# Longer score lead, and a separate later preparation schedule for the phases whose input arrives late

A Trainium2 kernel in raw Bass, reviewed for correctness before it was run.

## The reference

~~~python
import numpy as np
import jax
import jax.numpy as jnp
def _softmax(x, axis=-1):
    return jax.nn.softmax(x, axis=axis)
def _gelu(x):
    return jax.nn.gelu(x, approximate=True)
def _silu(x):
    return jax.nn.silu(x)
def _sigmoid(x):
    return jax.nn.sigmoid(x)
def _layernorm(x, axis=-1, eps=1e-05):
    m = jnp.mean(x, axis=axis, keepdims=True)
    v = jnp.var(x, axis=axis, keepdims=True)
    return (x - m) / jnp.sqrt(v + eps)
def _scatter_add(tgt, idx, src, axis=0):
    return tgt.at[idx].add(src)
def _segment_sum(src, seg, n):
    return jax.ops.segment_sum(src, seg, n)
kernel_name = 'mk_hybrid_d1_jaxref_r4_7b71c8'
def setup_inputs(seed: int=0):
    np.random.seed(seed)
    _w = jnp.asarray
    def _L0_attn_a_setup():
        import jax, jax.numpy as jnp
        import numpy as np
        EMBED = 256
        HEADS = 16
        HEAD_DIM = EMBED // HEADS
        key = jax.random.key(seed)
        k1, k2, k3, k4, k5 = jax.random.split(key, 5)
        scale = 1.0 / np.sqrt(EMBED)
        return {'x': jax.random.normal(k1, (4, 512, EMBED), dtype=jnp.float32), 'qkv_w': jax.random.uniform(k2, (3 * EMBED, EMBED), minval=-scale, maxval=scale, dtype=jnp.float32), 'qkv_b': jax.random.uniform(k3, (3 * EMBED,), minval=-scale, maxval=scale, dtype=jnp.float32), 'out_w': jax.random.uniform(k4, (EMBED, EMBED), minval=-scale, maxval=scale, dtype=jnp.float32), 'out_b': jax.random.uniform(k5, (EMBED,), minval=-scale, maxval=scale, dtype=jnp.float32)}
    _L0_attn_a_in = _L0_attn_a_setup()
    def _L0_attn_b_setup():
        import jax, jax.numpy as jnp
        import numpy as np
        D_MODEL = 256
        NUM_HEADS = 16
        D_K = D_MODEL // NUM_HEADS
        MAX_SEQ_LEN = 1024
        THETA = 10000.0
        def _rope_tables(seq_len):
            pos = jnp.arange(seq_len, dtype=jnp.float32)
            pair = jnp.arange(D_K // 2, dtype=jnp.float32)
            rates = THETA ** (-(2.0 * pair) / D_K)
            angles = pos[:, None] * rates[None, :]
            return (jnp.cos(angles), jnp.sin(angles))
        def _apply_rope(x, cos, sin):
            x_even = x[..., 0::2]
            x_odd = x[..., 1::2]
            r_even = x_even * cos - x_odd * sin
            r_odd = x_even * sin + x_odd * cos
            out = jnp.stack([r_even, r_odd], axis=-1)
            return out.reshape(x.shape)
        key = jax.random.key(seed)
        ks = jax.random.split(key, 5)
        x = jax.random.normal(ks[0], (1, 1024, D_MODEL), dtype=jnp.float32)
        Wq = jax.random.truncated_normal(ks[1], -2.0, 2.0, (D_MODEL, D_MODEL), dtype=jnp.float32) * D_MODEL ** (-0.5)
        Wk = jax.random.truncated_normal(ks[2], -2.0, 2.0, (D_MODEL, D_MODEL), dtype=jnp.float32) * D_MODEL ** (-0.5)
        Wv = jax.random.truncated_normal(ks[3], -2.0, 2.0, (D_MODEL, D_MODEL), dtype=jnp.float32) * D_MODEL ** (-0.5)
        Wo = jax.random.truncated_normal(ks[4], -2.0, 2.0, (D_MODEL, D_MODEL), dtype=jnp.float32) * D_MODEL ** (-0.5)
        return {'x': x, 'Wq': Wq, 'Wk': Wk, 'Wv': Wv, 'Wo': Wo}
    _L0_attn_b_in = _L0_attn_b_setup()
    def _L0_ffn_setup():
        import jax, jax.numpy as jnp
        import numpy as np
        D_MODEL = 256
        DEPTH = 8
        M = 2 ** DEPTH
        N_INTERNAL = M - 1
        B, T = (8, 1024)
        def _leaf_probs(gate):
            BT = gate.shape[0]
            lp = jnp.ones((BT, M), dtype=gate.dtype)
            for level in range(DEPTH):
                n = 2 ** level
                half = M // (2 * n)
                g = gate[:, n - 1:2 * n - 1]
                f = jnp.stack([1.0 - g, g], axis=-1)
                f = jnp.broadcast_to(f[..., None], (BT, n, 2, half))
                lp = lp * f.reshape(BT, M)
            return lp
        key = jax.random.key(seed)
        ks = jax.random.split(key, 7)
        x = jax.random.normal(ks[0], (B, T, D_MODEL), dtype=jnp.float32)
        Wq = jax.random.normal(ks[1], (D_MODEL, D_MODEL), dtype=jnp.float32) * 0.02
        routers = jax.random.normal(ks[2], (N_INTERNAL, D_MODEL), dtype=jnp.float32) * 0.02
        leaf_keys = jax.random.normal(ks[3], (M, D_MODEL), dtype=jnp.float32) * 0.02
        leaf_values = jax.random.normal(ks[4], (M, D_MODEL), dtype=jnp.float32) * 0.02
        Wout_w = jax.random.normal(ks[5], (D_MODEL, D_MODEL), dtype=jnp.float32) * 0.02
        Wout_b = jax.random.normal(ks[6], (D_MODEL,), dtype=jnp.float32) * 0.02
        return {'x': x, 'Wq': Wq, 'routers': routers, 'leaf_keys': leaf_keys, 'leaf_values': leaf_values, 'Wout_w': Wout_w, 'Wout_b': Wout_b}
    _L0_ffn_in = _L0_ffn_setup()
    _d = {'L0_attn_a_x': _L0_attn_a_in['x'], 'L0_attn_a_qkv_w': _L0_attn_a_in['qkv_w'], 'L0_attn_a_qkv_b': _L0_attn_a_in['qkv_b'], 'L0_attn_a_out_w': _L0_attn_a_in['out_w'], 'L0_attn_a_out_b': _L0_attn_a_in['out_b'], 'L0_attn_b_Wq': _L0_attn_b_in['Wq'], 'L0_attn_b_Wk': _L0_attn_b_in['Wk'], 'L0_attn_b_Wv': _L0_attn_b_in['Wv'], 'L0_attn_b_Wo': _L0_attn_b_in['Wo'], 'L0_ffn_Wq': _L0_ffn_in['Wq'], 'L0_ffn_routers': _L0_ffn_in['routers'], 'L0_ffn_leaf_keys': _L0_ffn_in['leaf_keys'], 'L0_ffn_leaf_values': _L0_ffn_in['leaf_values'], 'L0_ffn_Wout_w': _L0_ffn_in['Wout_w'], 'L0_ffn_Wout_b': _L0_ffn_in['Wout_b']}
    _x0 = _d['L0_attn_a_x']
    _d['L0_attn_a_x'] = jax.random.normal(jax.random.fold_in(jax.random.key(seed), 1), (8, 512, 256), dtype=_x0.dtype)
    del _x0
    return _d
def reference(L0_attn_a_x, L0_attn_a_qkv_w, L0_attn_a_qkv_b, L0_attn_a_out_w, L0_attn_a_out_b, L0_attn_b_Wq, L0_attn_b_Wk, L0_attn_b_Wv, L0_attn_b_Wo, L0_ffn_Wq, L0_ffn_routers, L0_ffn_leaf_keys, L0_ffn_leaf_values, L0_ffn_Wout_w, L0_ffn_Wout_b):
    def _L0_attn_a_ref(x, qkv_w, qkv_b, out_w, out_b):
        import jax, jax.numpy as jnp
        import numpy as np
        EMBED = 256
        HEADS = 16
        HEAD_DIM = EMBED // HEADS
        b, n, _ = x.shape
        qkv = (jnp.einsum('bne,fe->bnf', x, qkv_w) + qkv_b).reshape(b, n, 3, HEADS, HEAD_DIM)
        q, k, v = (qkv[:, :, 0], qkv[:, :, 1], qkv[:, :, 2])
        scores = jnp.einsum('bnhd,bmhd->bhnm', q, k) / jnp.sqrt(jnp.float32(HEAD_DIM))
        attn = jax.nn.softmax(scores, axis=-1)
        out = jnp.einsum('bhnm,bmhd->bnhd', attn, v).reshape(b, n, EMBED)
        return jnp.einsum('bne,fe->bnf', out, out_w) + out_b
    def _L0_attn_b_ref(x, Wq, Wk, Wv, Wo):
        import jax, jax.numpy as jnp
        import numpy as np
        D_MODEL = 256
        NUM_HEADS = 16
        D_K = D_MODEL // NUM_HEADS
        MAX_SEQ_LEN = 1024
        THETA = 10000.0
        def _rope_tables(seq_len):
            pos = jnp.arange(seq_len, dtype=jnp.float32)
            pair = jnp.arange(D_K // 2, dtype=jnp.float32)
            rates = THETA ** (-(2.0 * pair) / D_K)
            angles = pos[:, None] * rates[None, :]
            return (jnp.cos(angles), jnp.sin(angles))
        def _apply_rope(x, cos, sin):
            x_even = x[..., 0::2]
            x_odd = x[..., 1::2]
            r_even = x_even * cos - x_odd * sin
            r_odd = x_even * sin + x_odd * cos
            out = jnp.stack([r_even, r_odd], axis=-1)
            return out.reshape(x.shape)
        b, s, _ = x.shape
        def split_heads(t):
            return t.reshape(b, s, NUM_HEADS, D_K).transpose(0, 2, 1, 3)
        q = split_heads(x @ Wq.T)
        k = split_heads(x @ Wk.T)
        v = split_heads(x @ Wv.T)
        cos, sin = _rope_tables(s)
        q = _apply_rope(q, cos, sin)
        k = _apply_rope(k, cos, sin)
        scores = jnp.einsum('bhqd,bhkd->bhqk', q, k) / jnp.sqrt(jnp.float32(D_K))
        causal = jnp.tril(jnp.ones((s, s), dtype=bool))
        scores = jnp.where(causal, scores, jnp.float32(-1000000000.0))
        probs = jax.nn.softmax(scores, axis=-1)
        attn = jnp.einsum('bhqk,bhkd->bhqd', probs, v)
        attn = attn.transpose(0, 2, 1, 3).reshape(b, s, D_MODEL)
        return attn @ Wo.T
    def _L0_ffn_ref(x, Wq, routers, leaf_keys, leaf_values, Wout_w, Wout_b):
        import jax, jax.numpy as jnp
        import numpy as np
        D_MODEL = 256
        DEPTH = 8
        M = 2 ** DEPTH
        N_INTERNAL = M - 1
        B, T = (8, 1024)
        def _leaf_probs(gate):
            BT = gate.shape[0]
            lp = jnp.ones((BT, M), dtype=gate.dtype)
            for level in range(DEPTH):
                n = 2 ** level
                half = M // (2 * n)
                g = gate[:, n - 1:2 * n - 1]
                f = jnp.stack([1.0 - g, g], axis=-1)
                f = jnp.broadcast_to(f[..., None], (BT, n, 2, half))
                lp = lp * f.reshape(BT, M)
            return lp
        Bv, Tv, d = x.shape
        q = jnp.einsum('btd,ed->bte', x, Wq)
        q_flat = q.reshape(Bv * Tv, d)
        gate = jax.nn.sigmoid(q_flat @ routers.T)
        leaf_prob = _leaf_probs(gate)
        ret = (leaf_prob @ leaf_values).reshape(Bv, Tv, d)
        return jnp.einsum('btd,ed->bte', ret, Wout_w) + Wout_b
    x = L0_attn_a_x
    x = x + _L0_attn_a_ref(_layernorm(x, axis=-1), L0_attn_a_qkv_w, L0_attn_a_qkv_b, L0_attn_a_out_w, L0_attn_a_out_b)
    x = x + _L0_ffn_ref(_layernorm(x, axis=-1), L0_ffn_Wq, L0_ffn_routers, L0_ffn_leaf_keys, L0_ffn_leaf_values, L0_ffn_Wout_w, L0_ffn_Wout_b)
    x = x + _L0_attn_b_ref(_layernorm(x, axis=-1), L0_attn_b_Wq, L0_attn_b_Wk, L0_attn_b_Wv, L0_attn_b_Wo)
    x = x + _L0_ffn_ref(_layernorm(x, axis=-1), L0_ffn_Wq, L0_ffn_routers, L0_ffn_leaf_keys, L0_ffn_leaf_values, L0_ffn_Wout_w, L0_ffn_Wout_b)
    return x
_drawn_inputs = setup_inputs
def setup_inputs(seed=0):
    import zlib
    import numpy as np
    out = dict(_drawn_inputs(seed))
    spreads = {}
    factors = {'L0_ffn_Wq': 8.0, 'L0_ffn_routers': 8.0, 'L0_ffn_leaf_values': 8.0, 'L0_ffn_Wout_w': 8.0}
    for name, (base, spread) in spreads.items():
        noise = np.random.default_rng([zlib.crc32(name.encode()), seed]).standard_normal(out[name].shape)
        drawn = base * np.exp(spread * noise) if base else spread * noise
        out[name] = jnp.asarray(drawn.astype(out[name].dtype))
    for name, factor in factors.items():
        out[name] = (out[name] * factor).astype(out[name].dtype)
    return out
~~~

## The kernel before

This version passed the check below.

Parts that the change does not touch are left out, as marked.

~~~python
from contextlib import ExitStack
import numpy as np
import concourse.bass as bass
from concourse import mybir
F32 = mybir.dt.float32
BF16 = mybir.dt.bfloat16
ALU = mybir.AluOpType
ACT = mybir.ActivationFunctionType
AX_X = mybir.AxisListType.X
P = 128
BATCH, T, D = 8, 512, 256
HEADS = 16
DH = D // HEADS
PAIRS = DH // 2
TILES = T // P
KC = D // P
LEVELS = 8
LEAVES = 2 ** LEVELS
NODES = LEAVES - 1
EPS = 1e-5
THETA = 10000.0
SCALE = float(DH) ** -0.5
MASKED = -1e30
DMA = 16
GROUP = 4
GROUPS = HEADS // GROUP
COLS = 32
BLOCKS = P // COLS
VALUE = DH + 1
QUERY_PARTS = (0, 0, 0, 1, 1, 2)
KEY_PARTS = (0, 1, 2, 0, 1, 0)
SPLITS = len(QUERY_PARTS)
SPLIT_ROWS = SPLITS * DH
SHIFT_ROW = SPLIT_ROWS
STACK_ROWS = SPLIT_ROWS + 1
STEPS = GROUPS * TILES
SLOTS = STEPS * GROUP
GROUP_SLOTS = SLOTS // GROUPS
LEAD = 24
SHIFT_LAG = 2
MIX_LAG = 8
OUT_LAG = MIX_LAG + 1
TURN_LAG = MIX_LAG + 5
RING = 4
SCORE_BANKS = 3
PHASES = 2 * BATCH
AHEAD = 3
FINISH = (
    ("bias_input", 0, (), 1), ("bias_input", 1, (), 3),
    ("turn_attended", 0, (13,), 14), ("turn_attended", 1, (14,), 15),
    ("project_out", 0, (18, 19), 20), ("moments", 0, (), 21),
    ("project_out", 1, (21, 22), 23), ("moments", 1, (), 23), ("spread", 0, (), 24),
    ("normalize", 0, (), 27), ("normalize", 1, (), 28),
    ("turn_normed", 0, (30,), 31), ("turn_normed", 1, (31,), 32),
    ("gates", 0, (35, 37), 38), ("gates", 1, (38, 39), 40),
    ("leaves", 0, (), 42), ("leaves", 1, (), 43), ("leaves", 2, (), 44), ("leaves", 3, (), 45), ("leaves", 4, (), 46),
    ("turn_leaves", 0, (49,), 50), ("turn_leaves", 1, (53,), 54),
    ("mix", 0, (58, 59), 60), ("mix", 1, (61, 62), 63),
)
PREPARE = (
    ("moments", 0, (), 37 - SLOTS), ("moments", 1, (), 38 - SLOTS), ("spread", 0, (), 39 - SLOTS),
    ("normalize", 0, (), 47 - SLOTS), ("normalize", 1, (), 48 - SLOTS),
    ("turn_normed", 0, (50 - SLOTS,), 51 - SLOTS), ("turn_normed", 1, (54 - SLOTS,), 55 - SLOTS),
    ("heads_k", 0, (1, 2), 3), ("heads_k", 1, (3, 5), 6), ("heads_q", 0, (6, 7), 8), ("heads_q", 1, (10, 11), 12),
    ("values", 0, (26, 27), 28), ("values", 1, (43, 45), 46),
)
PREPARE_PLAIN = PREPARE + (
    ("high_k", 0, (), 3), ("rest_k", 0, (), 4), ("middle_k", 0, (), 5), ("low_k", 0, (), 6),
    ("high_k", 1, (), 6), ("rest_k", 1, (), 7), ("middle_k", 1, (), 8), ("low_k", 1, (), 9),
    ("high_q", 0, (), 8), ("rest_q", 0, (), 10), ("middle_q", 0, (), 11), ("low_q", 0, (), 12),
    ("high_q", 1, (), 12), ("rest_q", 1, (), 13), ("middle_q", 1, (), 14), ("low_q", 1, (), 15),
)
PREPARE_CAUSAL = PREPARE + (
    ("products_k", 0, (), 4), ("products_k", 1, (), 4), ("products_k", 2, (), 7), ("products_k", 3, (), 7),
    ("rotate_k", 0, (), 10), ("rotate_k", 1, (), 11), ("high_k", 0, (), 11), ("high_k", 1, (), 12),
    ("products_q", 0, (), 12), ("products_q", 1, (), 12), ("products_q", 2, (), 14), ("products_q", 3, (), 14),
    ("rest_k", 0, (), 12), ("rest_k", 1, (), 13), ("middle_k", 0, (), 13), ("middle_k", 1, (), 14),
    ("low_k", 0, (), 16), ("low_k", 1, (), 16), ("rotate_q", 0, (), 18), ("rotate_q", 1, (), 19),
    ("high_q", 0, (), 19), ("high_q", 1, (), 20), ("rest_q", 0, (), 20), ("rest_q", 1, (), 21),
    ("middle_q", 0, (), 21), ("middle_q", 1, (), 22), ("low_q", 0, (), 22), ("low_q", 1, (), 23),
)
PREPARE_FIRST = (
    ("moments", 0), ("spread", 0), ("normalize", 0), ("moments", 1), ("spread", 1), ("normalize", 1),
    ("turn_normed", 0), ("turn_normed", 1), ("heads_k", 0), ("heads_k", 1), ("high_k", 0), ("heads_q", 0),
    ("high_k", 1), ("heads_q", 1), ("rest_k", 0), ("rest_k", 1), ("middle_k", 0), ("high_q", 0), ("middle_k", 1),
    ("high_q", 1), ("low_k", 0), ("low_k", 1), ("rest_q", 0), ("rest_q", 1), ("middle_q", 0), ("middle_q", 1),
    ("low_q", 0), ("low_q", 1), ("values", 0), ("values", 1),
)
FINISH_LAST = (
    ("turn_attended", 0), ("turn_attended", 1), ("project_out", 0), ("moments", 0), ("spread", 0),
    ("project_out", 1), ("normalize", 0), ("moments", 1), ("spread", 1), ("normalize", 1), ("turn_normed", 0),
    ("gates", 0), ("turn_normed", 1), ("gates", 1),
    ("leaves", 0), ("leaves", 1), ("leaves", 2), ("leaves", 3), ("leaves", 4),
    ("leaves", 5), ("leaves", 6), ("leaves", 7), ("leaves", 8), ("leaves", 9),
    ("turn_leaves", 0), ("mix", 0), ("turn_leaves", 1), ("mix", 1),
)
LEAF_LEVELS = ((0, 1, 2, 3), (4, 5), (6,), (7,), (7,))
BANK_STEPS = ("turn_attended", "project_out", "turn_normed", "gates", "turn_leaves", "mix", "heads_k", "heads_q",
              "values")
PLAIN_DMAS, CAUSAL_DMAS = 2 * SPLITS, 4 * SPLITS
EVENTS = (
    "scores_full", "max_done", "shift_row", "shift_sent0", "shift_sent1", "keyed_full",
    "exp_done", "causal_done", "mixed_done", "out_ready", "out_turned", "inverse_done", "attended",
    "moments_done", "spread_done", "variance", "rstd", "normed", "turned_full", "turned", "added_full",
    "x_ready", "biased", "gates_full", "gates", "level_done", "heads_full", "raw_ready", "product_done",
    "rotated", "high", "rest", "middle", "low", "values_full", "values_ready", "stacked0", "stacked1",
    "x_loaded", "x_again", "moved", "kept", "stored",
)
def causal(n):
    return n >= PHASES - AHEAD or (n >= AHEAD and n % 2 == AHEAD % 2)
def element(n):
    if n >= PHASES - AHEAD:
        return n - PHASES + BATCH
    return n if n < AHEAD else (n - AHEAD) // 2 + (0 if causal(n) else AHEAD)
def alone(n):
    return n < 0 or n >= PHASES
def tiles(i, n):
    return range(2 * i, 2 * i + 2) if alone(n) else range(TILES)
def ready_late(m):
    return m in (1, AHEAD, PHASES - 1)
def work_of(n):
    if n > 0:
        yield from ((slots, slot, step, i, n - 1) for step, i, slots, slot in FINISH)
    for m in range(max(n + 1, 1), min(n + 3, PHASES)):
        for step, i, slots, slot in PREPARE_CAUSAL if causal(m) else PREPARE_PLAIN:
            slots, slot = [(max(at, 0) if ready_late(m) else at) + SLOTS * (m - 1 - n) for at in slots], \
                (max(slot, 0) if ready_late(m) else slot) + SLOTS * (m - 1 - n)
            if 0 <= slot < SLOTS:
                yield slots, slot, step, i, m
def schedule(n):
    due = {}
    for _, slot, step, i, m in sorted(work_of(n), key=lambda w: w[1]):
        due.setdefault(slot, []).append((step, i, m))
    return due
def matmul_schedule(n):
    due = {}
    for slots, _, step, i, m in sorted(work_of(n), key=lambda w: w[1]):
        for part, slot in enumerate(slots):
            due.setdefault(slot, []).append((step, i, m, part))
    return due
def score_unit(n, slot):
    n, unit = n + (slot + LEAD) // SLOTS, (slot + LEAD) % SLOTS
    return n, unit, unit // 16, unit % 16 // TILES, unit % TILES
def score_bank(n, unit):
    return (unit + n % 2) % SCORE_BANKS
def units_since(n, unit):
    before = [(p, u) for p in (n - 1, n) for u in range(SLOTS) if (p, u) < (n, unit)]
    return next(i for i, (p, u) in enumerate(reversed(before)) if score_bank(p, u) == score_bank(n, unit))
def shift_due(n, unit):
    return unit % 16 == SHIFT_LAG and 16 < n * SLOTS + unit < PHASES * SLOTS + 16
def out_due(n, slot):
    if slot % GROUP_SLOTS == (GROUP_SLOTS - GROUP + TURN_LAG) % GROUP_SLOTS and (n > 0 or slot >= TURN_LAG):
        return (slot // GROUP_SLOTS - (1 if TURN_LAG >= GROUP else 0)) % GROUPS
    return None
def work_banks():
    uses = [(step, i, 0, -1) for step, i in PREPARE_FIRST if step in BANK_STEPS]
    for n in range(PHASES + 1):
        for slot in range(-LEAD if n == 0 else 0, SLOTS if n < PHASES else 0):
            if slot >= 0:
                if out_due(n, slot) is not None:
                    uses.append(("turn_out", n, slot))
                uses += [(step, i, m, n) for step, i, m, part in matmul_schedule(n).get(slot, ()) if part == 0]
    uses.append(("turn_out", PHASES, 0))
    uses += [(step, i, PHASES - 1, PHASES) for step, i in FINISH_LAST if step in BANK_STEPS]
    return {use: at % 2 for at, use in enumerate(uses)}
class Count:
    def __init__(self):
        self.n = dict.fromkeys(EVENTS, 0)
        self.last_read = {}
    def add(self, event, times=1):
        self.n[event] += times
    def some(self, event, back=0):
        return self.n[event] > back
    def of(self, event, back=0):
        return self.n[event] - back
# ... lines 176 to 178 left out
def build(nc, x, w, out):
    with ExitStack() as ctx:
        def sb(name, shape, dt=F32):
            return ctx.enter_context(nc.sbuf_tensor(name, shape, dt))
        def bank(name, shape):
            return ctx.enter_context(nc.psum_tensor(name, shape, F32))
        def sem(name):
            return ctx.enter_context(nc.semaphore(name))
# ... lines 187 to 195 left out
        minus_half = sb("minus_half", [P, TILES])
        x_in = sb("x_in", [P, TILES, D])
        x_again = sb("x_again", [P, TILES, D])
        x_plain = sb("x_plain", [P, TILES, D])
        x_moved = sb("x_moved", [P, TILES, D])
        x_kept = sb("x_kept", [P, TILES, D])
        x_causal = sb("x_causal", [P, TILES, D])
# ... lines 203 to 216 left out
        inverse = sb("inverse", [P, TILES, GROUP])
        moments = sb("moments", [P, TILES, 6])
        spread = sb("spread", [P, TILES, 2])
        variance = sb("variance", [P, TILES])
        rstd = sb("rstd", [P, TILES])
# ... lines 222 to 232 left out
        def rest_of(which, m):
            return halves_of(1) if which == "q" and not causal(m) else halves_of(4)
        ps_max = [bank(f"ps_max{i}", [P, T]) for i in range(SCORE_BANKS)]
        ps_key = [bank(f"ps_key{i}", [P, T]) for i in range(2)]
# ... lines 237 to 249 left out
        ones_made = sem("ones_made")
        ones_set = sem("ones_set")
        fold_full = sem("fold_full")
        leaf_sum = sem("leaf_sum")
        folded = sem("folded")
        FIRST = ("a_k", "a_q", "a_v", "a_k_bias", "a_q_bias", "a_v_bias")
        FOLD = ("ffn_q", "routers", "leaf_values", "ffn_o", "ffn_bias")
        REST = ("a_o", "b_q", "b_k", "b_v", "b_o", "a_o_bias", "cosine", "sine")
        block = ctx.enter_context(nc.Block())
        def load_weight(eng, name, loaded):
            by_rows = lambda ap: ap.rearrange("(k p) n -> p k n", p=P)
            if name in weights:
                dst, src = weights[name][:, :, :], by_rows(w[name])
            elif name in head_bias:
                dst, src = head_bias[name][:, :], w[name]
            elif name in wide_bias:
                dst, src = wide_bias[name][:, :], w[name].partition_broadcast(P)
            elif name == "ffn_bias":
                dst, src = attended[:, 0, :], w[name].partition_broadcast(P)
            elif name in ("cosine", "sine"):
                dst, src = (cosine if name == "cosine" else sine)[:, :], w[name]
            else:
                at = FOLD.index(name)
                dst, src = staged(at, w[name].shape[1]), by_rows(w[name])
            eng.dma_start(dst, src).then_inc(loaded, DMA)
        def program(core, steps, opening, closing):
            def phase(n):
                due = schedule(n)
                for slot in range(SLOTS):
                    core(n, slot)
                    for step, i, m in due.get(slot, ()):
                        if step in steps:
                            steps[step](m, i, n, bank_of.get((step, i, m, n)))
            for step, i in PREPARE_FIRST:
                if step in steps:
                    steps[step](0, i, -1, bank_of.get((step, i, 0, -1)))
            opening()
            for n in range(PHASES):
                phase(n)
            closing()
            for step, i in FINISH_LAST:
                if step in steps:
                    steps[step](PHASES - 1, i, PHASES, bank_of.get((step, i, PHASES - 1, PHASES)))
        def stream(m, n):
            if n >= m:
                return x_causal if causal(m) else x_plain
            return x_in if not causal(m) else x_moved if m < PHASES - 1 else x_plain
        def kept(m):
            return x_kept if m < PHASES - 2 else x_moved if m < PHASES - 1 else x_plain
        @block.sync
        def _(sp):
            count = Count()
            def one(tensor, e):
                return tensor[e].rearrange("(t p) d -> p t d", p=P)
            def load_x(m):
                if count.some("normed"):
                    sp.wait_ge(on["normed"], count.of("normed"))
                    sp.nop(nofuse=True)
                sp.dma_start(x_in[:, :, :], one(x, element(m))).then_inc(on["x_loaded"], DMA)
            def load_again(m):
                if count.some("x_ready"):
                    sp.wait_ge(on["x_ready"], count.of("x_ready"))
                    sp.nop(nofuse=True)
                sp.dma_start(x_again[:, :, :], one(x, element(m))).then_inc(on["x_again"], DMA)
            def send_shift(n, slot):
                n, unit, g, _, _ = score_unit(n, slot)
                if not shift_due(n, unit):
                    return
                n, g = (n, g - 1) if g else (n - 1, GROUPS - 1)
                sp.wait_ge(on["shift_row"], count.next("shift_row"))
                sp.nop(nofuse=True)
                sent = on["shift_sent0"] if g % 2 == 0 else on["shift_sent1"]
                row = q_stack[n % 2][SHIFT_ROW:STACK_ROWS, GROUP * g:GROUP * (g + 1), :]
                row = row.rearrange("o j (t b q) -> o (j t) b q", t=TILES, b=BLOCKS)
                for b in range(BLOCKS):
                    sp.dma_start(row[:, :, b, :], shift_rows[g % 2][COLS * b:COLS * b + GROUP * TILES, :])\
                      .then_inc(sent, DMA)
            def core(n, slot):
                send_shift(n, slot)
                if slot == 0:
                    if n > 0:
                        count.add("keyed_full", SLOTS)
                    else:
                        load_x(1)
                if slot == 10 and n + 2 < PHASES and not causal(n + 2):
                    load_x(n + 2)
                if slot == 40 and not causal(n):
                    load_again(n)
            def stack(m, which, part):
                dst = (q_stack if which == "q" else k_stack)[m % 2]
                held = on["stacked0"] if m % 2 == 0 else on["stacked1"]
                for r, holds in enumerate(QUERY_PARTS if which == "q" else KEY_PARTS):
                    if holds == part and causal(m):
                        for c in range(2):
                            rows = slice(r + SPLITS * PAIRS * c, r + SPLITS * PAIRS * (c + 1), SPLITS)
                            sp.dma_start(dst[rows, :, :], parts[which][part][:, c, :]).then_inc(held, DMA)
                    elif holds == part:
                        sp.dma_start(dst[r:SPLIT_ROWS:SPLITS, :, :], parts[which][part][:, :, :]).then_inc(held, DMA)
            def stack_high(which):
# ... lines 349 to 367 left out
            def stack_low(which):
# ... lines 369 to 374 left out
                return step
            def normalize(m, i, n, bank):
                count.add("normed")
            def move():
# ... lines 379 to 382 left out
                if count.some("kept"):
                    sp.wait_ge(on["kept"], count.of("kept") * DMA)
                    sp.nop(nofuse=True)
                sp.dma_start(x_moved[:, :, :], x_plain[:, :, :]).then_inc(on["moved"], DMA)
                count.add("moved")
            def keep():
# ... lines 389 to 391 left out
                sp.nop(nofuse=True)
                sp.dma_start(x_kept[:, :, :], x_moved[:, :, :]).then_inc(on["kept"], DMA)
                count.add("kept")
            def project_out(m, i, n, bank):
                count.add("x_ready")
                if i == 1 and causal(m) and n < PHASES - AHEAD:
                    keep()
                    move()
            def mix(m, i, n, bank):
# ... lines 401 to 403 left out
                if i == 1 and m < 2:
                    move()
                if causal(m) and (i == 1 or alone(n)):
                    sp.wait_ge(on["x_ready"], count.of("x_ready"))
                    sp.nop(nofuse=True)
# ... lines 409 to 412 left out
            def opening():
                for slot in range(-LEAD, 0):
                    send_shift(0, slot)
            def closing():
# ... lines 417 to 426 left out
            program(core, dict(high_k=stack_high("k"), middle_k=stack_middle("k"),
                                          low_k=stack_low("k"), high_q=stack_high("q"),
                                          middle_q=stack_middle("q"), low_q=stack_low("q"),
                                          normalize=normalize, project_out=project_out, mix=mix),
                    opening, closing)
            sp.wait_ge(on["stored"], count.of("stored") * DMA)
        @block.gpsimd
        def _(pool):
# ... lines 435 to 469 left out
            def bias_input(m, i, n, bank):
                if not causal(m):
                    if i == 0:
                        pool.wait_ge(on["x_again"], count.next("x_again") * DMA)
                        pool.nop(nofuse=True)
                    add_bias(x_again, i, "a_o_bias")
            def spread_step(m, i, n, bank):
# ... lines 477 to 479 left out
                pool.tensor_tensor(rstd[:, some], variance[:, some], minus_half[:, some], ALU.pow)\
                    .then_inc(on["rstd"], 1)
            def normalize(m, i, n, bank):
                count.add("normed")
            def products(which):
                def step(m, i, n, bank):
                    if not causal(m):
                        return
                    c = i // 2
# ... lines 489 to 498 left out
            def heads(m, i, n, bank):
                if not causal(m):
                    count.add("raw_ready")
            def rotate(m, i, n, bank):
# ... lines 503 to 515 left out
            def closing():
                pass
            program(core, dict(bias_input=bias_input, spread=spread_step, normalize=normalize,
                                            heads_k=heads, heads_q=heads,
                                            products_k=products("k"), products_q=products("q"),
# ... lines 521 to 523 left out
        def _(act):
            count = Count()
            act.wait_ge(first_loaded, DMA * len(FIRST))
            def core(n, slot):
# ... lines 528 to 537 left out
                ended = (GROUP_SLOTS - GROUP + OUT_LAG) % GROUP_SLOTS
                if slot % GROUP_SLOTS == ended and (n > 0 or slot >= GROUP_SLOTS):
                    copy_out((slot // GROUP_SLOTS - 1) % GROUPS, OUT_LAG // GROUP)
            def copy_out(g, begun):
# ... lines 542 to 581 left out
            def values(m, i, n, bank):
                count.add("values_full")
                if causal(m):
                    act.wait_ge(on["values_full"], count.of("values_full"))
                    act.activation(values_of(m % 2)[:, 2 * i:2 * i + 2, :, 0:DH],
                                   by_tile(bank).rearrange("p t (h d) -> p t h d", h=HEADS), ACT.Copy)\
                       .then_inc(on["values_ready"], 1)
            program(core, dict(turn_attended=turn, turn_normed=turn, turn_leaves=turn, gates=gates,
                                           heads_k=heads("k"), heads_q=heads("q"), high_k=high_part("k"),
                                           high_q=high_part("q"), middle_k=middle_part("k"),
                                           middle_q=middle_part("q"), values=values), opening, closing)
        @block.vector
        def _(dve):
            count = Count()
            def largest(n, slot):
                n, unit, g, j, qt = score_unit(n, slot)
                if n < PHASES:
                    keys = P * (qt + 1) if causal(n) else T
                    dve.wait_ge(on["scores_full"], count.next("scores_full"))
                    src, dst = ps_max[score_bank(n, unit)][:, 0:keys], neg_max[g % 2][:, TILES * j + qt:TILES * j + qt + 1]
                    if causal(n):
                        dve.tensor_tensor_reduce(out=src, in0=src, in1=mask_b[:, T - keys:], scale=-1.0,
                                                 scalar=-MASKED, op0=ALU.add, op1=ALU.min, accum_out=dst)\
                           .then_inc(on["max_done"], 1)
                    else:
                        dve.tensor_reduce(out=dst, in_=src, axis=AX_X, op=ALU.max, negate=True)\
                           .then_inc(on["max_done"], 1)
                    count.add("max_done")
                if shift_due(n, unit):
                    h = (g + 1) % 2
                    sent = on["shift_sent0"] if h == 0 else on["shift_sent1"]
                    dve.wait_ge(on["max_done"], count.of("max_done", SHIFT_LAG + 1 if n < PHASES else 0))
                    if count.some(f"shift_sent{h}"):
                        dve.wait_ge(sent, count.of(f"shift_sent{h}") * DMA)
# ... lines 616 to 629 left out
            def core(n, slot):
                largest(n, slot)
                if out_due(n, slot) is not None:
                    divide(out_due(n, slot), bank_of["turn_out", n, slot])
            def opening():
                dve.wait_ge(constants, 6)
                dve.wait_ge(fold_loaded, DMA * len(FOLD))
                dve.wait_ge(fold_full, 1)
                for c in range(KC):
                    dve.tensor_copy(gate_w[:, c, 0:NODES], ps_max[c][:, 0:NODES]).then_inc(folded, 1)
                    dve.tensor_tensor(leaf_w[:, c, :], ps_key[c][:, 0:D], attended[:, 0, :], ALU.add)\
                       .then_inc(leaf_sum, 1)
                dve.wait_ge(leaf_sum, KC)
                dve.tensor_scalar(leaf_w[:, :, :], leaf_w[:, :, :], 2.0 ** -LEVELS, None, ALU.mult).then_inc(folded, 1)
                for slot in range(-LEAD, 0):
                    largest(0, slot)
            def closing():
                divide(GROUPS - 1, bank_of["turn_out", PHASES, 0])
            def add(m, i, bank, src):
                two = slice(2 * i, 2 * i + 2)
                dst = x_causal if causal(m) else x_plain
                dve.wait_ge(on["added_full"], count.next("added_full"))
                dve.tensor_tensor(dst[:, two, :], by_tile(bank), src[:, two, :], ALU.add).then_inc(on["x_ready"], 1)
                count.add("x_ready")
            def project_out(m, i, n, bank):
                if i == 0 and causal(m):
                    dve.wait_ge(on["kept"], count.of("kept") * DMA)
                    dve.wait_ge(on["stored"], count.next("stored") * DMA)
                elif not causal(m):
                    dve.wait_ge(on["biased"], count.next("biased"))
                    if i == 0 and count.some("moved"):
                        dve.wait_ge(on["moved"], count.of("moved") * DMA)
                add(m, i, bank, kept(m) if causal(m) else x_again)
                if i == 1 and causal(m) and n < PHASES - AHEAD:
                    count.add("kept")
                    count.add("moved")
            def mix(m, i, n, bank):
                add(m, i, bank, stream(m, n))
                if i == 1 and m < 2:
                    count.add("moved")
                    count.add("kept", m)
            def moments_step(m, i, n, bank):
                src = stream(m, n)
                if src is x_in and i == 0:
                    dve.wait_ge(on["x_loaded"], count.next("x_loaded") * DMA)
                elif src is x_moved and i == 0:
                    dve.wait_ge(on["moved"], count.of("moved") * DMA)
                elif n >= m or m == PHASES - 1:
                    dve.wait_ge(on["x_ready"], count.of("x_ready"))
                for t in (2 * i, 2 * i + 1):
                    last = dve.bn_stats(moments[:, t, :], src[:, t, :])
                last.then_inc(on["moments_done"], 1)
                count.add("moments_done")
            def spread_step(m, i, n, bank):
                dve.wait_ge(on["moments_done"], count.of("moments_done"))
                dve.nop(nofuse=True)
                some = tiles(i, n)
                for t in some:
                    last = dve.bn_aggr(spread[:, t, :], moments[:, t, :])
                last.then_inc(on["spread_done"], 1)
                dve.wait_ge(on["spread_done"], count.next("spread_done"))
                some = slice(some[0], some[-1] + 1)
                dve.tensor_scalar(variance[:, some], spread[:, some, 1], EPS, None, ALU.add)\
                   .then_inc(on["variance"], 1)
            def normalize(m, i, n, bank):
                src = stream(m, n)
                if i == 0 or alone(n):
                    dve.wait_ge(on["rstd"], count.next("rstd"))
                if i == 0:
                    if n < m and count.some("low"):
                        dve.wait_ge(on["low"], count.of("low"))
                    elif n >= m and count.some("rest"):
                        dve.wait_ge(on["rest"], count.of("rest"))
                dst = normed_heads if n < m else normed_block
                for t in (2 * i, 2 * i + 1):
                    last = dve.tensor_scalar(dst[:, t, :], src[:, t, :], spread[:, t, 0:1], rstd[:, t:t + 1],
                                             ALU.subtract, ALU.mult)
                last.then_inc(on["normed"], 1)
            def leaves(m, i, n, bank):
                some, i = tiles(i // len(LEAF_LEVELS), n), i % len(LEAF_LEVELS)
                if i == 0:
                    count.add("gates", len(some) // 2)
                    dve.wait_ge(on["gates"], count.of("gates"))
                    dve.wait_ge(on["low"], count.of("low"))
                some = slice(some[0], some[-1] + 1)
                for level in LEAF_LEVELS[i]:
                    nodes = 2 ** level
                    gate = tanh_gates[:, some, nodes - 1:2 * nodes - 1]
                    above = leaf_probs[(level + 1) % 2][:, some, 0:nodes]
                    below = leaf_probs[level % 2][:, some, 0:2 * nodes].rearrange("p t (n s) -> p t n s", s=2)
                    left, right = level < LEVELS - 1 or i == 3, level < LEVELS - 1 or i == 4
                    if level == 0:
                        dve.tensor_scalar(below[:, :, :, 0], gate, -1.0, 1.0, ALU.mult, ALU.add)
                        last = dve.tensor_scalar(below[:, :, :, 1], gate, 1.0, None, ALU.add)
# ... lines 724 to 733 left out
            def rotate(which):
                def step(m, i, n, bank):
                    if not causal(m):
                        return
                    if i == 0:
# ... lines 739 to 757 left out
            def values(m, i, n, bank):
                dst = values_of(m % 2)[:, 2 * i:2 * i + 2, :, 0:DH]
                src = by_tile(bank).rearrange("p t (h d) -> p t h d", h=HEADS)
                if m == 0 and i == 0:
                    dve.wait_ge(first_loaded, DMA * len(FIRST))
                count.add("values_full")
                if not causal(m):
                    dve.wait_ge(on["values_full"], count.of("values_full"))
                    bias = wide_bias["a_v_bias"][:, :].rearrange("p (h d) -> p h d", h=HEADS).unsqueeze(1)
                    dve.tensor_tensor(dst, src, bias.broadcast_to([P, 2, HEADS, DH]), ALU.add)\
                       .then_inc(on["values_ready"], 1)
            program(core, dict(project_out=project_out, mix=mix, moments=moments_step, spread=spread_step,
                                           normalize=normalize, leaves=leaves, rotate_k=rotate("k"),
                                           rotate_q=rotate("q"), rest_k=rest_part("k"), rest_q=rest_part("q"),
                                           low_k=low_step, low_q=low_step, values=values),
                    opening, closing)
        @block.tensor
        def _(pe):
# ... lines 776 to 798 left out
            def ahead(n, slot):
                n, unit, g, j, qt = score_unit(n, slot)
                if n < PHASES:
                    scores(n, unit, g, j, qt)
            def by_key(n, slot):
# ... lines 804 to 816 left out
            def mixed(n, step, begun):
# ... lines 818 to 829 left out
                for j in range(GROUP):
                    at = VALUE * (HEADS * kb + GROUP * g + j)
                    last = pe.matmul(ps_out[COLS * j:COLS * j + COLS, q0:T], v_flat[n % 2][:, at:at + COLS],
                                     probs[step % RING][:, j, q0:T], start=(kb == 0), stop=(kb == TILES - 1),
                                     tile_position=(0, COLS * j))
# ... lines 835 to 841 left out
            def core(n, slot):
                ahead(n, slot)
                if out_due(n, slot) is not None:
                    turn_out(out_due(n, slot), 1, bank_of["turn_out", n, slot])
                by_key(n, slot)
                if slot % GROUP == MIX_LAG % GROUP:
                    step = (slot - MIX_LAG) // GROUP
                    if step >= 0:
                        mixed(n, step, MIX_LAG - GROUP + 1)
                    elif n > 0:
                        mixed(n - 1, step + STEPS, MIX_LAG - GROUP + 1)
            def opening():
# ... lines 854 to 864 left out
                pe.wait_ge(ones_set, 2 * DMA)
                for slot in range(-LEAD, 0):
                    ahead(0, slot)
            def closing():
                for late in range(MIX_LAG // GROUP):
                    step = STEPS - MIX_LAG // GROUP + late
                    mixed(PHASES - 1, step, SLOTS - GROUP * (step + 1))
                turn_out(GROUPS - 1, 0, bank_of["turn_out", PHASES, 0])
            def turn_tiles(src, i, bank):
                take(bank, "turned")
                for k in range(KC):
                    for t in range(2):
                        last = pe.transpose(by_tile(bank)[:, k, P * t:P * t + P], src[:, 2 * i + t, P * k:P * k + P],
                                            ident[:, :])
                last.then_inc(on["turned_full"], 1)
            def turn_attended(m, i, n, bank, parts):
                pe.wait_ge(on["attended"], count.of("attended"))
                turn_tiles(attended, i, bank)
            def turn_normed(m, i, n, bank, parts):
                pe.wait_ge(on["normed"], count.next("normed"))
                turn_tiles(normed_heads if n < m else normed_block, i, bank)
            def turn_leaves(m, i, n, bank, parts):
                if i == 0 or alone(n):
                    count.add("level_done", LEVELS + 1)
                    pe.wait_ge(on["level_done"], count.of("level_done"))
# ... lines 890 to 909 left out
            def heads(which):
# ... lines 911 to 920 left out
                return step
            steps = dict(turn_attended=turn_attended, turn_normed=turn_normed, turn_leaves=turn_leaves,
                         project_out=project_out, gates=gates, mix=mix, values=values,
                         heads_k=heads("k"), heads_q=heads("q"))
# ... lines 925 to 928 left out
            opening()
            for n in range(PHASES):
                due = matmul_schedule(n)
                for slot in range(SLOTS):
                    core(n, slot)
                    for step, i, m, part in due.get(slot, ()):
                        steps[step](m, i, n, bank_of[step, i, m, n], (part,))
            closing()
            for step, i in FINISH_LAST:
                if step in steps:
                    steps[step](PHASES - 1, i, PHASES, bank_of[step, i, PHASES - 1, PHASES], whole)
def by_pairs(weight):
    inner = weight.shape[1:]
# ... lines 942 to 949 left out
def kernel(**inputs):
# ... lines 951 to 966 left out
    w = {n[3:]: nc.dram_tensor(n, v.shape, F32, kind="ExternalInput").ap() for n, v in arrays.items()}
    out = nc.dram_tensor("out", (BATCH, T, D), F32, kind="ExternalOutput").ap()
# ... lines 969 to 971 left out
~~~

## The change

The change issues the score matmuls 28 slots ahead instead of 24, so that each group's shift row is sent four slots earlier relative to its use. Phases 1, 3 and 15, whose input is ready only when the preceding phase starts, get their own timetable. Their layernorm and transposes are spread over slots 0 to 8 by `LATE` instead of being clamped to slot 0, and the rest of their preparation moves back by `LATE_BY = 9` slots. Phase 3 reads its stream straight from `x_plain` rather than waiting for the copy into `x_moved`.

~~~diff
--- before.py
+++ after.py
@@ -35,9 +35,9 @@
 STACK_ROWS = SPLIT_ROWS + 1
 STEPS = GROUPS * TILES
 SLOTS = STEPS * GROUP
 GROUP_SLOTS = SLOTS // GROUPS
-LEAD = 24
+LEAD = 28
 SHIFT_LAG = 2
 MIX_LAG = 8
 OUT_LAG = MIX_LAG + 1
 TURN_LAG = MIX_LAG + 5
@@ -78,8 +78,13 @@
     ("low_k", 0, (), 16), ("low_k", 1, (), 16), ("rotate_q", 0, (), 18), ("rotate_q", 1, (), 19),
     ("high_q", 0, (), 19), ("high_q", 1, (), 20), ("rest_q", 0, (), 20), ("rest_q", 1, (), 21),
     ("middle_q", 0, (), 21), ("middle_q", 1, (), 22), ("low_q", 0, (), 22), ("low_q", 1, (), 23),
 )
+LATE = {
+    ("moments", 0): ((), 0), ("moments", 1): ((), 1), ("spread", 0): ((), 1), ("normalize", 0): ((), 3),
+    ("normalize", 1): ((), 4), ("turn_normed", 0): ((6,), 7), ("turn_normed", 1): ((7,), 8),
+}
+LATE_BY = 9
 PREPARE_FIRST = (
     ("moments", 0), ("spread", 0), ("normalize", 0), ("moments", 1), ("spread", 1), ("normalize", 1),
     ("turn_normed", 0), ("turn_normed", 1), ("heads_k", 0), ("heads_k", 1), ("high_k", 0), ("heads_q", 0),
     ("high_k", 1), ("heads_q", 1), ("rest_k", 0), ("rest_k", 1), ("middle_k", 0), ("high_q", 0), ("middle_k", 1),
@@ -117,17 +122,24 @@
 def tiles(i, n):
     return range(2 * i, 2 * i + 2) if alone(n) else range(TILES)
 def ready_late(m):
     return m in (1, AHEAD, PHASES - 1)
+def prepare_work(m):
+    for step, i, slots, slot in PREPARE_CAUSAL if causal(m) else PREPARE_PLAIN:
+        if not ready_late(m):
+            yield slots, slot, step, i
+        elif slot < 0:
+            slots, slot = LATE[step, i]
+            yield slots, slot, step, i
+        else:
+            yield tuple(at + LATE_BY for at in slots), slot + LATE_BY, step, i
 def work_of(n):
     if n > 0:
         yield from ((slots, slot, step, i, n - 1) for step, i, slots, slot in FINISH)
     for m in range(max(n + 1, 1), min(n + 3, PHASES)):
-        for step, i, slots, slot in PREPARE_CAUSAL if causal(m) else PREPARE_PLAIN:
-            slots, slot = [(max(at, 0) if ready_late(m) else at) + SLOTS * (m - 1 - n) for at in slots], \
-                (max(slot, 0) if ready_late(m) else slot) + SLOTS * (m - 1 - n)
-            if 0 <= slot < SLOTS:
-                yield slots, slot, step, i, m
+        for slots, slot, step, i in prepare_work(m):
+            if 0 <= slot + SLOTS * (m - 1 - n) < SLOTS:
+                yield tuple(at % SLOTS for at in slots), slot % SLOTS, step, i, m
 def schedule(n):
     due = {}
     for _, slot, step, i, m in sorted(work_of(n), key=lambda w: w[1]):
         due.setdefault(slot, []).append((step, i, m))
@@ -292,9 +304,9 @@
                     steps[step](PHASES - 1, i, PHASES, bank_of.get((step, i, PHASES - 1, PHASES)))
         def stream(m, n):
             if n >= m:
                 return x_causal if causal(m) else x_plain
-            return x_in if not causal(m) else x_moved if m < PHASES - 1 else x_plain
+            return x_in if not causal(m) else x_plain if ready_late(m) else x_moved
         def kept(m):
             return x_kept if m < PHASES - 2 else x_moved if m < PHASES - 1 else x_plain
         @block.sync
         def _(sp):
@@ -673,9 +685,9 @@
                 if src is x_in and i == 0:
                     dve.wait_ge(on["x_loaded"], count.next("x_loaded") * DMA)
                 elif src is x_moved and i == 0:
                     dve.wait_ge(on["moved"], count.of("moved") * DMA)
-                elif n >= m or m == PHASES - 1:
+                elif n >= m or src is x_plain:
                     dve.wait_ge(on["x_ready"], count.of("x_ready"))
                 for t in (2 * i, 2 * i + 1):
                     last = dve.bn_stats(moments[:, t, :], src[:, t, :])
                 last.then_inc(on["moments_done"], 1)
~~~

## The check

The check is the build for the chip, then a run in the instruction-level simulator with its race detector on. The run must end, and the outputs must be finite and agree with the reference within bounds. The ways it can end:

A. it passes
B. a data race: two accesses to the same memory (SBUF, PSUM or DRAM) that nothing orders, a PSUM bank conflict among them
C. a semaphore race: a wait that different increments can meet, or an increment or clear that is not ordered with a wait and can change what the wait sees
D. deadlock or hang: instructions wait on each other for ever, whether the build finds the cycle, the simulator stops, or the run times out
E. NaN or inf turns up in an output or on the way
F. wrong values: finite, but they differ from the reference by more than the check allows
G. a read of memory that was never written or still holds another tile's data, or an access out of bounds
H. the build refuses the kernel: no space, an operand or instruction that the hardware rules do not allow, or a check of the builder such as low-precision accumulation
I. the chip stops the program with an error

## The review, before the run

**Work banks: the least trusted place.** `work_banks` alternates two PSUM banks over the uses, `at % 2`, in the order in which the PE issues each use's part 0. Use k therefore lands in the bank of use k-2. It may take that bank only when use k-2 is complete and evacuated.

In the old timetable every evacuation slot of use k-2 is at or before the first matmul slot of use k. For example, `heads_k 1` is evacuated at slot 6 before `turn_out` at 9, and `values 1` at 46 before `turn_normed 0` at 50.

Phase n=2 holds the FINISH work of phase 1, late preparation of m=3, and the early part of m=4. Its uses are now:
- `turn_normed 0` at 6, evacuated at 7
- `turn_normed 1` at 7, evacuated at 8
- `turn_out` at 9
- `heads_k 0` at (10, 11), evacuated at 12
- `heads_k 1` at (12, 14), evacuated at 15
- `turn_attended 0` at 13, evacuated at 14
- `turn_attended 1` at 14, evacuated at 15

`turn_attended 1` is two uses after `heads_k 1`, so they share a bank. At slot 14 the second half of `heads_k 1` is still due. Both entries have evacuation slot 15. `sorted(..., key=lambda w: w[1])` is stable and `work_of` yields FINISH first. The PE list for slot 14 is therefore `turn_attended 1` part 0, then `heads_k 1` part 1.

`turn_tiles` begins with `take(bank, "turned")`. Its body is not shown, but `Count.last_read` and the event argument suggest that it waits for the reader registered at the bank's previous take. That reader is the ACT copy of `heads_k 1`, which waits for `heads_full`, which only the matmul queued behind this wait can raise. The PE would block itself. ACT, DVE, Pool and SP then stop behind it.

If `take` does not register the reader at part 0, the transpose overwrites a half-built projection.

The same collision recurs in phase 14 (m=15). Phase 0 escapes, because FINISH needs `n > 0`.

A second suspect in phase 2 is `values 1` at (52, 54), evacuated at 55. `turn_leaves 1` follows at 53, then `turn_normed 1` of m=4 at 54 in the bank of `values 1`. PE slot 54 would need an ACT step of slot 55. If ACT's slot-55 core waits for that slot's `by_key`, this is another cycle.

**Other bank uses in phase 2.** `heads_q 0` at 15 follows an evacuation at 14. `project_out 0` at 18 follows 15, `heads_q 1` at 19 follows 17, and `gates 1` at 38 follows 37. These are safe.

**Phase 0.** `heads_q 0` at 15 follows 12, `turn_normed 1` of m=2 at 54 follows 51, and `turn_out` at 57 follows 55. No conflict.

**LEAD = 28.** Score units, maxima and shifts move together. The shift of group g falls at slot 16g-10 instead of 16g-6. The opening covers units 0 to 27 with one shift, at unit 18. `units_since` and the three-bank rotation do not depend on LEAD. Late `low_q 1` ends at slot 32 and the first score is at 36, behind the stacking semaphores.

**x_plain for m=3.** `mix` of phase 0 writes it at slot 63 of phase 1. Moments and normalize read it at slots 0, 1, 3 and 4 of phase 2, after the `x_ready` wait. The next write is `project_out 0` at slot 20, behind the `moved` and `added_full` waits.

**x_in.** Phase 1 is normalized at slots 3 and 4 of phase 0. `load_x(2)` at slot 10 waits for the updated `normed` count. `x_loaded` counts 1, 2, 3 match the first three loads.

**Turned activations of the heads.** At slot 54 `values 1` precedes the m=4 transpose in PE order, so the overwriting ACT copy follows the read through `turned_full`.

**Indices and numerics.** The latest shifted slot is 55, below 64. `at % SLOTS` maps the negative slots as before. `LATE` covers all seven negative entries. No arithmetic, shape or dtype changes.

Chances: A 4%, B 5%, C 1%, D 84%, E 1%, F 3%, G 1%, H 1%, I 0%.

Forecast: D

## The result

The version deadlocked.

~~~text
DeadlockException: Deadlock detected!
simulate(): machine quiescent with 31 timeline(s) still parked — deadlock:
  core 0 I-10332: parked on DeviceAcquire { device: Engine { engine: PE, component: WAIT_STAGE }, role: OTHER, parts: DeviceParts { mask: 65535, mode: 0 } }
  core 0 I-10332: parked on SemWait { wait: SyncWait { sync_type: semaphore, id: 127, ant_name: Some("raw_ready"), wait_mode: sem_ge_imm, wait_value: Some(14), wait_reg: None }, receive_overhead_ns: 29 }
  core 0 I-10333: parked on DeviceAcquire { device: Engine { engine: PE, component: WAIT_STAGE }, role: OTHER, parts: DeviceParts { mask: 65535, mode: 0 } }
  core 0 I-10334: parked on DeviceAcquire { device: Engine { engine: PE, component: WAIT_STAGE }, role: OTHER, parts: DeviceParts { mask: 65535, mode: 0 } }
  core 0 I-10335: parked on DeviceAcquire { device: Engine { engine: PE, component: WAIT_STAGE }, role: OTHER, parts: DeviceParts { mask: 65535, mode: 0 } }
  core 0 I-10336: parked on DeviceAcquire { device: Engine { engine: PE, component: WAIT_STAGE }, role: OTHER, parts: DeviceParts { mask: 65535, mode: 0 } }
  core 0 I-10338: parked on DeviceAcquire { device: Engine { engine: PE, component: WAIT_STAGE }, role: OTHER, parts: DeviceParts { mask: 65535, mode: 0 } }
  core 0 I-10340: parked on DeviceAcquire { device: Engine { engine: PE, component: WAIT_STAGE }, role: OTHER, parts: DeviceParts { mask: 65535, mode: 0 } }
  core 0 I-10342: parked on DeviceAcquire { device: Engine { engine: PE, component: WAIT_STAGE }, role: OTHER, parts: DeviceParts { mask: 65535, mode: 0 } }
  core 0 I-1232: parked on SemWait { wait: SyncWait { sync_type: semaphore, id: 127, ant_name: Some("raw_ready"), wait_mode: sem_ge_imm, wait_value: Some(14), wait_reg: None }, receive_overhead_ns: 8 }
  core 0 I-230: parked on SemWait { wait: SyncWait { sync_type: semaphore, id: 130, ant_name: Some("high"), wait_mode: sem_ge_imm, wait_value: Some(14), wait_reg: None }, receive_overhead_ns: 0 }
  core 0 I-2479: parked on SemWait { wait: SyncWait { sync_type: semaphore, id: 105, ant_name: Some("keyed_full"), wait_mode: sem_ge_imm, wait_value: Some(144), wait_reg: None }, receive_overhead_ns: 8 }
  core 0 I-2481: parked on DeviceAcquire { device: Engine { engine: Activation, component: WAIT_STAGE }, role: OTHER, parts: DeviceParts { mask: 65535, mode: 0 } }
  core 0 I-2483: parked on DeviceAcquire { device: Engine { engine: Activation, component: WAIT_STAGE }, role: OTHER, parts: DeviceParts { mask: 65535, mode: 0 } }
[cut]
~~~

## The repair

A later version passed the same check. Against the failing version:

~~~diff
--- before.py
+++ after.py
@@ -76,18 +76,20 @@
     ("products_q", 0, (), 12), ("products_q", 1, (), 12), ("products_q", 2, (), 14), ("products_q", 3, (), 14),
     ("rest_k", 0, (), 12), ("rest_k", 1, (), 13), ("middle_k", 0, (), 13), ("middle_k", 1, (), 14),
     ("low_k", 0, (), 16), ("low_k", 1, (), 16), ("rotate_q", 0, (), 18), ("rotate_q", 1, (), 19),
     ("high_q", 0, (), 19), ("high_q", 1, (), 20), ("rest_q", 0, (), 20), ("rest_q", 1, (), 21),
     ("middle_q", 0, (), 21), ("middle_q", 1, (), 22), ("low_q", 0, (), 22), ("low_q", 1, (), 23),
 )
 LATE = {
     ("moments", 0): ((), 0), ("moments", 1): ((), 1), ("spread", 0): ((), 1), ("normalize", 0): ((), 3),
     ("normalize", 1): ((), 4), ("turn_normed", 0): ((6,), 7), ("turn_normed", 1): ((7,), 8),
+    ("heads_k", 0): ((9, 10), 10), ("heads_k", 1): ((11, 12), 12), ("heads_q", 0): ((15, 16), 16),
+    ("heads_q", 1): ((20, 20), 20), ("values", 0): ((26, 27), 28), ("values", 1): ((43, 45), 46),
 }
 LATE_BY = 9
 PREPARE_FIRST = (
     ("moments", 0), ("spread", 0), ("normalize", 0), ("moments", 1), ("spread", 1), ("normalize", 1),
     ("turn_normed", 0), ("turn_normed", 1), ("heads_k", 0), ("heads_k", 1), ("high_k", 0), ("heads_q", 0),
     ("high_k", 1), ("heads_q", 1), ("rest_k", 0), ("rest_k", 1), ("middle_k", 0), ("high_q", 0), ("middle_k", 1),
     ("high_q", 1), ("low_k", 0), ("low_k", 1), ("rest_q", 0), ("rest_q", 1), ("middle_q", 0), ("middle_q", 1),
     ("low_q", 0), ("low_q", 1), ("values", 0), ("values", 1),
 )
@@ -121,23 +123,22 @@
     return n < 0 or n >= PHASES
 def tiles(i, n):
     return range(2 * i, 2 * i + 2) if alone(n) else range(TILES)
 def ready_late(m):
     return m in (1, AHEAD, PHASES - 1)
 def prepare_work(m):
     for step, i, slots, slot in PREPARE_CAUSAL if causal(m) else PREPARE_PLAIN:
         if not ready_late(m):
             yield slots, slot, step, i
-        elif slot < 0:
-            slots, slot = LATE[step, i]
-            yield slots, slot, step, i
+        elif (step, i) in LATE:
+            yield *LATE[step, i], step, i
         else:
-            yield tuple(at + LATE_BY for at in slots), slot + LATE_BY, step, i
+            yield slots, slot + LATE_BY, step, i
 def work_of(n):
     if n > 0:
         yield from ((slots, slot, step, i, n - 1) for step, i, slots, slot in FINISH)
     for m in range(max(n + 1, 1), min(n + 3, PHASES)):
         for slots, slot, step, i in prepare_work(m):
             if 0 <= slot + SLOTS * (m - 1 - n) < SLOTS:
                 yield tuple(at % SLOTS for at in slots), slot % SLOTS, step, i, m
 def schedule(n):
     due = {}
~~~

## Which parts matter

Each of these was run through the same check:

- only the part of the repair at lines 85 to 85 (from `}`) of the failing version: deadlocked, as before
- only the part of the repair at lines 130 to 134 (from `elif slot < 0:`) of the failing version: deadlocked, as before

## Why

The fault lies in the timetable that `prepare_work` gives the late phases. For m = 3 its line `yield tuple(at + LATE_BY for at in slots), slot + LATE_BY, step, i` moves `("heads_k", 1, (3, 5), 6)` to matmul slots 12 and 14 and evacuation slot 15. The FINISH table did not move: `("turn_attended", 0, (13,), 14), ("turn_attended", 1, (14,), 15)`.

`work_banks` alternates two PSUM banks over uses ordered by their first matmul. In phase 2 the uses run `heads_k 0` (10), `heads_k 1` (12), `turn_attended 0` (13), `turn_attended 1` (14). So `turn_attended 1` gets the bank of `heads_k 1`. It needs that bank at slot 14, while the copy that empties it is listed at slot 15.

The printed counts fit this place. Four heads steps for each of m = 0, 1, 2 give `raw_ready` 12, so m = 3 raises 13 with `heads_k 0` and 14 with `heads_k 1`. With one `keyed_full` per slot, 144 = 2 × 64 + 16, which is slot 15 of phase 2.

The PE's code order is:
1. `by_key(2, 14)`.
2. `turn_attended 1`, which takes its bank and waits for `raw_ready` 14. It sorts first because both entries have key 15 and `work_of` yields FINISH first.
3. `heads_k 1` part 1.
4. `by_key(2, 15)`, which would bring `keyed_full` to 144.

ACT's code order is:
1. The core of slot 15, which waits for `keyed_full` 144.
2. The `turn_attended 1` copy, also listed at slot 15 and also sorted first, which needs the transposes behind the PE's blocked take.
3. The `heads_k 1` copy, which would raise `raw_ready` to 14.

The PE therefore waits at its step 2 for ACT's step 3. ACT waits at its step 1 for the PE's step 4. The tool shows both ends: I-10332 parked on `raw_ready` 14 among PE entries, and I-2479 parked on `keyed_full` 144 next to I-2481 and I-2483, which are parked waiting to enter ACT's wait stage. The other waits on `raw_ready` 14 and `high` 14 are downstream.

A second knot lies in the same order: `heads_k 1` part 1 is itself behind the blocked take. Swapping the two slot-14 entries would not free the program, since ACT would still stop at `keyed_full` 144 (not run).

The repair gives the heads and values steps their own entries in `LATE` and reads them through `elif (step, i) in LATE:`. `heads_k 1` becomes `((11, 12), 12)`, so its copy is listed before slot 14. This is a cure: the waits stay and the order can now satisfy them.

Both parts are needed. With the entries alone, `elif slot < 0:` never looks them up for heads, so the timetable is unchanged and the run deadlocked. With the lookup alone, heads fall to the else branch, which no longer shifts `slots`. `heads_k 0` then stands at PE slot 1, ahead of `turn_normed 0` at slot 6, which takes its bank while the copy that empties it is listed at slot 12; that run deadlocked too, and its printout is not shown.

Within the repaired version, dropping the shift of `slots` changes nothing, because every remaining entry has an empty tuple. `LEAD = 28`, the `stream` change and the `src is x_plain` wait are untouched by the repair, which passes with them.

Two things are not settled. No run separates the six new entries. The failing timetable also has `values 1` evacuated at slot 55 while `turn_normed 1` of m = 4 takes its bank at slot 54. That looks like a second cycle of the same kind, but the run never reached it; the repair moves `values 1` back to `((43, 45), 46)`.

## On a chip

It would hang on a chip as well: the cycle is made of real semaphore waits in in-order instruction streams. The Trainium skill's page "TensorE: Matmul & The Clock Gate" says that matmuls stay in program order and only weight loads are pulled ahead, and its page "Debugging Trainium Hangs" lists an unsatisfiable set of semaphore waits as a cause of a hang.

## The review in hindsight

The forecast was right, and the deciding step was the bank count for phase 2: `turn_attended 1` two uses after `heads_k 1`, taken at slot 14 against an evacuation at slot 15. The guess that `take` waits for the previous reader was confirmed by the PE's wait on `raw_ready` 14.

One detail of the cycle was incomplete. The review said the copy "waits for `heads_full`, which only the matmul queued behind this wait can raise". The tool shows a stop at `keyed_full` 144, which fits ACT's core of slot 15, before it reaches the `turn_attended 1` copy and then the `heads_k 1` copy. The review gave that form only for its second suspect, `values 1`: "If ACT's slot-55 core waits for that slot's `by_key`, this is another cycle." It applies to the first suspect too, and it shows that the tie in the sort order is not essential to the hang.

## What to carry to other kernels

When part of a static schedule is shifted, recount every shared ring or bank against the entries that were not shifted. For each reuse, compare the slot of the take with the slot of the step that empties the previous use. If the consumer engine's slot s also waits for the producer's slot s, check that a take at slot s depends on no consumer step listed later than s, and on none at s unless the take follows that slot's signal. Check also that neither that consumer step nor any step before it in the consumer's order needs work that the producer issues after the take. A table of exceptions does nothing unless the lookup reaches its keys: here the new entries alone left the deadlock in place.
